# A change to a kernel

A Trainium2 kernel in raw Bass. Each change is traced through the code before it is run; then its result is given, and at the end why.

## The inputs

From the reference program:

~~~python
kernel_name = 'mk_gnn_resnorm_d1_gnn_r64_a62aba'
_drawn_inputs = setup_inputs
def setup_inputs(seed: int=0):
    np.random.seed(seed)
    _w = jnp.asarray
    def _rec_inputs():
        import jax
        import jax.numpy as jnp
        _gk = jax.random.key(seed)
        x = -0.0003713 + 1 * jax.random.normal(jax.random.fold_in(_gk, 1), (100000, 128), jnp.float32)
        src = jax.random.randint(jax.random.fold_in(_gk, 2), (50000,), 0, 100000, jnp.int32)
        dst = jnp.minimum((100000 * jax.random.uniform(jax.random.fold_in(_gk, 3), (50000,)) ** 2.0).astype(jnp.int32), 99999)
        _o = jnp.argsort(dst, stable=True)
        src = src[_o]
        dst = dst[_o]
        edge_attr_64 = 0.000155561 + 1.00019 * jax.random.normal(jax.random.fold_in(_gk, 11), (50000, 64), jnp.float32)
        return (x, src, dst, edge_attr_64)
    x, src, dst, edge_attr_64 = _rec_inputs()
    def _L0_gnn_setup():
        import jax, jax.numpy as jnp
        import numpy as np
        N, E, D, ED = (100000, 9375, 128, 64)
        RMS_EPS = 1.1920929e-07
        DEG_POWER = 0.5
        key = jax.random.key(seed)
        ks = jax.random.split(key, 12)
        s = 0.05
        return {'x': jax.random.normal(ks[0], (N, D), jnp.float32), 'edge_index': jax.random.randint(ks[1], (2, E), 0, N, jnp.int32), 'edge_attr': jax.random.normal(ks[2], (E, ED), jnp.float32), 'W1n': jax.random.normal(ks[3], (D, D), jnp.float32) * s, 'b1n': jnp.zeros((D,), jnp.float32), 'W2n': jax.random.normal(ks[4], (D, D), jnp.float32) * s, 'b2n': jnp.zeros((D,), jnp.float32), 'W1e': jax.random.normal(ks[5], (ED, D), jnp.float32) * s, 'b1e': jnp.zeros((D,), jnp.float32), 'W2e': jax.random.normal(ks[6], (D, D), jnp.float32) * s, 'b2e': jnp.zeros((D,), jnp.float32), 'gin_eps': jnp.float32(0.0), 'rms_w': jnp.ones((D,), jnp.float32)}
    _L0_gnn_all = _L0_gnn_setup()
    _L0_gnn_in = {k: v for k, v in _L0_gnn_all.items() if k in ('W1n', 'b1n', 'W2n', 'b2n', 'W1e', 'b1e', 'W2e', 'b2e', 'gin_eps', 'rms_w')}
    del _L0_gnn_all
    return {'x': x, 'src': src, 'dst': dst, 'edge_attr_64': edge_attr_64, 'L0_gnn_W1n': _L0_gnn_in['W1n'], 'L0_gnn_b1n': _L0_gnn_in['b1n'], 'L0_gnn_W2n': _L0_gnn_in['W2n'], 'L0_gnn_b2n': _L0_gnn_in['b2n'], 'L0_gnn_W1e': _L0_gnn_in['W1e'], 'L0_gnn_b1e': _L0_gnn_in['b1e'], 'L0_gnn_W2e': _L0_gnn_in['W2e'], 'L0_gnn_b2e': _L0_gnn_in['b2e'], 'L0_gnn_gin_eps': _L0_gnn_in['gin_eps'], 'L0_gnn_rms_w': _L0_gnn_in['rms_w']}
def setup_inputs(seed=0):
    import zlib
    import numpy as np
    out = dict(_drawn_inputs(seed))
    spreads = {'L0_gnn_b1n': (0.0, 0.413),
     'L0_gnn_b2n': (0.0, 0.1),
     'L0_gnn_b1e': (0.0, 2.0),
     'L0_gnn_b2e': (0.0, 2.0),
     'L0_gnn_rms_w': (1.0, 0.2)}
    factors = {'edge_attr_64': 6.833, 'L0_gnn_W1e': 6.826, 'L0_gnn_W2e': 5.415}
    for name, (base, spread) in spreads.items():
        noise = np.random.default_rng([zlib.crc32(name.encode()), seed]).standard_normal(out[name].shape)
        drawn = base * np.exp(spread * noise) if base else spread * noise
        out[name] = jnp.asarray(drawn.astype(out[name].dtype))
    for name, factor in factors.items():
        out[name] = (out[name] * factor).astype(out[name].dtype)
    return out
~~~

## The kernel

This version passes the check below. Parts that the changes do not touch are left out, as marked.

~~~python
import concourse.bass as bass
from concourse import mybir
from contextlib import ExitStack
class Count:
    def __init__(self, i, per, base, first=1, last=2):
        self.i, self.per, self.base, self.first, self.last = i, per, base, first, last
    def __add__(self, k):
        return Count(self.i, self.per, self.base + k, self.first, self.last)
    def __sub__(self, k):
        return Count(self.i, self.per, self.base - k, self.first, self.last)
    def __mul__(self, k):
        return Count(self.i, self.per * k, self.base * k, self.first, self.last)
# ... lines 13 to 15 left out
    def below(self, limit):
        lo, hi = self.per * self.first + self.base, self.per * (self.last - 1) + self.base
        assert hi < limit or lo >= limit
        return hi < limit
    def value(self):
        return self.i * self.per + self.base if self.base >= 0 else self.i * self.per - -self.base
def build(nc, x, src, dst, edge_attr, W1n, b1n, W2n, b2n, W1e, b1e, W2e, b2e, gin_eps, rms_w, out):
# ... lines 23 to 28 left out
    P = 128
    N, D = x.shape
    E, ED = edge_attr.shape
# ... lines 32 to 34 left out
    TB = 4
    W = TB * P
    G = 7
    T = -(-E // (P * G * 2 * TB)) * G * 2 * TB
    TG = T // G
    SEG = P * TG
    BATCHES = T // TB
    GB = TG // TB
# ... lines 43 to 47 left out
    XS = 34
# ... lines 49 to 51 left out
    CHUNK = 14
    STAGES = 3
    CHUNKS = T // CHUNK
# ... lines 55 to 61 stand in the diff
    LOW = 2 * P
# ... lines 63 to 69 stand in the diff
    HIGHS = -(-N // KEYS)
    DIGIT = 2048
    CANDS = -(-E // DIGIT)
    COLS = HIGHS + CANDS
    assert COLS <= W // 2 and 2 * HIGH <= HIGHS * KCH and HIGH <= W and DIGIT * CANDS < 65504
    assert E < 65504 and (N + P) * 2 < 2 ** 24
# ... lines 76 to 78 left out
    SPB = BN // TB
    BROWS = BN * P
    BLOCKS = -(-N // BROWS)
    LASTC = (N - (BLOCKS - 1) * BROWS) // P
    assert 0 < LASTC < BN and NREM
    STEPS = SPB * BLOCKS
    XR, AR = 4, 4
    RR, ZR = 4, 16
# ... lines 87 to 94 stand in the diff
    spill_d = nc.dram_tensor("sums_scratch", (P, T, D), f32)
    with ExitStack() as ctx:
        def sb(name, shape, dt=f32):
            return ctx.enter_context(nc.sbuf_tensor(name, shape, dt))
        def sem(name):
            return ctx.enter_context(nc.semaphore(name))
        def sems(name, n):
            return [sem(f"{name}{i}") for i in range(n)]
        ident = sb("ident", [P, P])
# ... lines 104 to 124 left out
        bias = sb("bias", [P, 2, TB, D], bf16)
# ... lines 126 to 131 left out
        def sb(name, shape, dt=f32):
            return counting.enter_context(nc.sbuf_tensor(name, shape, dt))
        hi_i = sb("hi_i", [P, T], i32)
        lo_i = sb("lo_i", [P, T], i32)
        src_key_i = sb("src_key_i", [P, T], i32)
        src_top_i = sb("src_top_i", [P, T], i32)
        counting.close()
        listing = ctx.enter_context(ExitStack())
        def sb(name, shape, dt=f32):
            return listing.enter_context(nc.sbuf_tensor(name, shape, dt))
# ... lines 142 to 144 left out
        def sb(name, shape, dt=f32):
            return ctx.enter_context(nc.sbuf_tensor(name, shape, dt))
        staged = sb("staged", [P, STAGES, CHUNK, D])
        persistent, early = ctx, ctx.enter_context(ExitStack())
        def sb(name, shape, dt=f32):
            return early.enter_context(nc.sbuf_tensor(name, shape, dt))
        xs = sb("xs", [P, XS, TB, D])
        zeros = sb("zeros", [P, BN, D])
        dst_x = sb("dst_x", [P, G, TG + 2], i32)
        dst_hi = sb("dst_hi", [P, T])
        dst_step = sb("dst_step", [P, T])
        dst_low = sb("dst_low", [P, BATCHES])
        src_key = sb("src_key", [P, T])
        gidx_i = sb("gidx_i", [P, G, TG], i32)
        dst_f = sb("dst_f", [P, G, TG + 2])
        high_b = sb("high_b", [BATCHES, W], f16)
# ... lines 161 to 172 left out
        src_x = sb("src_x", [P, T], i32)
        src_top = sb("src_top", [P, T])
        cont = sb("cont", [P, T])
        length = sb("length", [P, T])
        deg = sb("deg", [P, DR, TB])
        root = sb("root", [P, 2, TB])
        ds = sb("ds", [P, 2, TB])
        digits = sb("digits", [P, KCH, COLS], f16)
        ea = sb("ea", [P, ER, 2 * TB, ED])
        highq = sb("highq", [P, ER, 2 * W], f16)
        stepping = early.enter_context(ExitStack())
        def sb(name, shape, dt=f32):
            return stepping.enter_context(nc.sbuf_tensor(name, shape, dt))
        steps = sb("steps", [P, CS, TB, LOW], f16)
        stepping.close()
        def sb(name, shape, dt=f32):
            return early.enter_context(nc.sbuf_tensor(name, shape, dt))
        picks = sb("picks", [P, 2, KCH, W], f16)
        summing = early.enter_context(ExitStack())
        def sb(name, shape, dt=f32):
            return summing.enter_context(nc.sbuf_tensor(name, shape, dt))
        oh_hi = sb("oh_hi", [P, CS, TB, HIGH], f16)
        cnt = sb("cnt", [P, 2, HIGH])
        cnt_i = sb("cnt_i", [P, 2, HIGH], i32)
        digit_i = sb("digit_i", [P, 2, HIGH], i32)
        change = sb("change", [P, P])
        corner = sb("corner", [P, 2, P])
        ones_f = sb("ones_f", [P, P])
# ... lines 201 to 205 left out
        cand_new = sb("cand_new", [P, CANDS])
        cand_own = sb("cand_own", [P, CANDS])
        cand_len = sb("cand_len", [P, CANDS])
        cand_len_i = sb("cand_len_i", [P, CANDS], i32)
        cand_low_i = sb("cand_low_i", [P, CANDS], i32)
        summing.close()
        def sb(name, shape, dt=f32):
            return early.enter_context(nc.sbuf_tensor(name, shape, dt))
        sums = sb("sums", [P, SUMP, 2 * TB, D])
        picked = sb("picked", [P, TB, COLS], f16)
        weights = sb("weights", [P, 2, TB, D])
        eaT = sb("eaT", [ED, 2, W])
        he = sb("he", [P, 2, W])
        msg = sb("msg", [P, 2, TB, D])
        early.close()
        def sb(name, shape, dt=f32):
            return persistent.enter_context(nc.sbuf_tensor(name, shape, dt))
        xn = sb("xn", [P, XR, BN, D])
# ... lines 224 to 244 left out
        ps = [ctx.enter_context(nc.psum_tensor(f"bank{i}", [P, 512], f32)) for i in range(8)]
        src_padded = sem("src_padded")
        dst_padded = sem("dst_padded")
        src_first = sem("src_first")
        src_rest = sem("src_rest")
        dst_in = sem("dst_in")
# ... lines 251 to 253 left out
        wts_in = sem("wts_in")
        bias_in = sem("bias_in")
        consts = sem("consts")
        ident_s = sem("ident_s")
# ... lines 258 to 262 left out
        dst_set = sem("dst_set")
        dst_cols = sem("dst_cols")
        src_parts = sem("src_parts")
        src_cols = sem("src_cols")
        high_turned = sem("high_turned")
        high_ready = sem("high_ready")
        high_out = sem("high_out")
        high_hot = sem("high_hot")
        steps_ready = sem("steps_ready")
        counted = sem("counted")
        cnt_ready = sem("cnt_ready")
        cnt_turned = sem("cnt_turned")
        digits_ready = sem("digits_ready")
        cand_in = sem("cand_in")
        cand_found = sem("cand_found")
        cand_summed = sem("cand_summed")
# ... lines 279 to 283 left out
        xs_in = sems("xs_in", XS)
# ... lines 285 to 294 left out
        eaT_done = sem("eaT_done")
        eaT_ready = sem("eaT_ready")
# ... lines 297 to 308 left out
        xn_in = sems("xn_in", XR)
# ... lines 310 to 321 left out
        xsc_ready = sem("xsc_ready")
# ... lines 323 to 332 left out
        fin_ready = sem("fin_ready")
# ... lines 334 to 340 left out
        def at(n):
            return n.value() if isinstance(n, Count) else n
        def need(eng, s, value):
            if isinstance(value, Count):
                assert value.per * value.first + value.base > 0
            if not (isinstance(value, int) and value <= 0):
                eng.wait_ge(s, at(value))
        def apart(eng, passed):
            eng.sem_inc(passed, 1)
        def run(eng, total, unroll, step, tail=0, peel=0):
            rounds = total // unroll - peel
            for n in range(unroll):
                step(n, n % unroll)
            with eng.Fori(1, rounds) as i:
                for u in range(unroll):
# ... lines 356 to 364 stand in the diff
            def looped(lo, hi):
# ... lines 366 to 383 stand in the diff
            if not isinstance(n, int) or n < STEPS + 4:
                return [(n - lag, u - lag)] if live(n - lag, STEPS) else []
            def reached(i):
                return min(STEPS + 4 - lag + 2 * (i - STEPS - 4), i - near)
            return [(m, m) for m in range(reached(n), min(reached(n + 1), STEPS))]
# ... lines 389 to 398 left out
        WEIGHTS = 8
# ... lines 400 to 402 left out
        DST_DMAS = G + 2
# ... lines 404 to 415 left out
        def store_step(eng, B, o, k):
            c, w = k * TB, min(TB, LASTC - k * TB)
            eng.wait_ge(fin_dve, SPB + k + 1)
            eng.wait_ge(fin_last, B * SPB + min(k + 1, SPB - 1))
            eng.dma_start(block_rows(out, B)[:, c:c + w, :], on[:, o, c:c + w, :]).then_inc(out_sent[o], 16)
        @block.sync
        def _(sp):
            def src_rows(lo, hi, s, n, landed):
                sp.dma_start(src_x[lo:hi, s * TG:s * TG + n],
                             bass.AP(src.tensor, (G - 1 - s) * SEG + lo * TG, [[TG, hi - lo], [1, n]])).then_inc(landed, 16)
            src_rows(0, ROWS, 0, TG, src_first)
            sp.wait_ge(src_padded, 1)
            src_rows(ROWS, FULL_P, 0, TG, src_first)
            src_rows(FULL_P, FULL_P + 1, 0, LAST_T, src_first)
# ... lines 430 to 435 stand in the diff
                    need(sp, agg_zeroed[k % ZERO_AHEAD], 16 * (k // ZERO_AHEAD))
                    sp.dma_start(ag_zero[:, c:c + w, :], zeros[:, 0:w, :]).then_inc(agg_zeroed[k % ZERO_AHEAD], 16)
            zero(0, 2)
            for o, i in ((w1e[:, :], W1e), (w2e[:, :], W2e), (w1n[:, :], W1n), (w2n[:, :], W2n),
# ... lines 440 to 443 left out
                sp.dma_start(o, i).then_inc(wts_in, 16)
# ... lines 445 to 451 left out
            sp.wait_ge(high_ready, 1)
            sp.dma_start(key_d[:].rearrange("(b c) -> b c", c=W), high_b[:, :]).then_inc(high_out, 16)
# ... lines 454 to 459 left out
            def edge_loads(q):
                s, first, v = q * 2 // GB, q * 2 * TB % TG, pair_rows(q)
                def rows(lo, hi, n):
                    sp.dma_start(ea[lo:hi, q % ER, 0:n, :].rearrange("p t d -> p (t d)"),
                                 bass.AP(edge_attr.tensor, ((G - 1 - s) * SEG + lo * TG + first) * ED,
                                         [[TG * ED, hi - lo], [1, n * ED]])).then_inc(ea_in[q % ER], 16)
# ... lines 466 to 496 left out
            sp.wait_ge(msg_ready, 2 * XS + SPB * XR)
# ... lines 498 to 511 left out
            for B in range(BLOCKS + OUT_LAG):
# ... lines 513 to 516 left out
                if XR <= B < BLOCKS:
                    sp.wait_ge(z_ready, (B - XR + 1) * SPB)
# ... lines 519 to 525 left out
                elif C >= 0:
                    sp.wait_ge(fin_ready, (C + 1) * SPB)
# ... lines 528 to 531 left out
            for o in range(OR):
                blocks = len(range(o, BLOCKS, OR))
                sp.wait_ge(out_sent[o], 16 * (blocks + SPB * int((BLOCKS - 1) % OR == o)))
        @block.gpsimd
        def _(pool):
            pool.memset(src_x[ROWS:P, 0:TG], 0).then_inc(src_padded, 1)
            pool.wait_ge(src_padded, 1)
            pool.memset(ident[:, :], 0.0).then_inc(consts, 1)
            pool.memset(low_m[:, :], 1.0).then_inc(consts, 1)
            pool.memset(up_m[:, :], 1.0).then_inc(consts, 1)
            pool.iota(iota_i[:, :], pattern=[[1, HIGH]], base=0, channel_multiplier=0).then_inc(consts, 1)
            pool.wait_ge(consts, 3)
            pool.affine_select(out=ident[:, :], in_=ident[:, :], compare_op=ALU.not_equal, fill=1.0, base=0,
                               pattern=[[-1, P]], channel_multiplier=1).then_inc(ident_s, 1)
            pool.iota(key_i[:, :], pattern=[[P, KCH]], base=0, channel_multiplier=1).then_inc(consts, 1)
            pool.iota(gidx_i[:, :, :], pattern=[[-SEG, G], [1, TG]], base=(G - 1) * SEG + 1, channel_multiplier=TG
                      ).then_inc(consts, 1)
            pool.iota(block_i[:, :], pattern=[[-BROWS, BLOCKS]], base=N - BROWS, channel_multiplier=0).then_inc(consts, 1)
            pool.iota(fin_no_i[:, :], pattern=[[1, 1]], base=N, channel_multiplier=1).then_inc(consts, 1)
            pool.affine_select(out=low_m[:, :], in_=low_m[:, :], compare_op=ALU.is_gt, fill=0.0, base=0,
                               pattern=[[-1, P]], channel_multiplier=1).then_inc(consts, 1)
# ... lines 553 to 563 stand in the diff
                    pool.wait_ge(src_rest, 16 * (G - 1))
                pool.indirect_dma_start(out=xs[:, b % XS, j, :], out_offset=None, in_=x,
                                        in_offset=bass.IndirectOffsetOnAxis(ap=src_x[:, t:t + 1], axis=0)
                                        ).then_inc(xs_in[b % XS], 16)
# ... lines 568 to 590 left out
            def join(s):
# ... lines 592 to 598 left out
                pool.indirect_dma_start(out=agg_rows, out_offset=bass.IndirectOffsetOnAxis(ap=fin_i[:, s:s + 1], axis=0),
                                        in_=joined[:, s, :], in_offset=None, bounds_check=N + P - 1,
                                        oob_is_err=True, compute_op=ALU.add).then_inc(group_done, 16)
# ... lines 602 to 605 left out
            pool.wait_ge(src_first, 48)
# ... lines 607 to 614 left out
            for t in range(T):
                scatter_on(t)
            join(G - 1)
# ... lines 618 to 624 stand in the diff
                    apart(pool, pool_passed)
                    for j in range(TB):
                        last = pool.tensor_scalar(xsc[:, s % 2, j, :], xn[:, xsl, h + j, :], rms[:, s, j:j + 1], 1.0,
# ... lines 628 to 637 stand in the diff
                        tiles = ()
                    if h == 0:
                        pool.wait_ge(mean_ready, at(B + 1))
                        pool.wait_ge(rstd_ready, at(B + 1))
                        need(pool, out_sent[o], B // OR * 16)
                        apart(pool, pool_passed)
                    for j in tiles:
                        last = pool.tensor_scalar(on[:, o, h + j, :], z[:, v, j, :],
                                                  neg_mean[:, v // SPB, h + j:h + j + 1],
# ... lines 647 to 653 stand in the diff
                act.dma_start(dst_x[lo:hi, s, first:first + n],
                              bass.AP(dst.tensor, (G - 1 - s) * SEG + lo * TG + first - 1, [[TG, hi - lo], [1, n]])
                              ).then_inc(dst_in, 16)
# ... lines 657 to 659 left out
            for s in range(1, G - 1):
                dst_rows(0, P, s, 0, TG + 2)
            dst_rows(0, 1, G - 1, 1, TG + 1)
# ... lines 663 to 684 stand in the diff
                act.activation(eaT[:, u % 2, :], ps[2][0:ED, :], ACT.Copy).then_inc(eaT_ready, 1)
            def edge_step(b):
                m, r = b - 3, (b - 3) % 2
                if 0 <= m < BATCHES:
                    act.wait_ge(root_ready, m + 1)
                    need(act, weighed, m - 1)
                    act.activation(ds[:, r, :], root[:, r, :], ACT.Copy, scale=eps_inv[:, 0:1]).then_inc(ds_ready, 1)
                if b < BATCHES:
                    act.wait_ge(h_done, b + 1)
                    need(act, m_done, b - 1)
                    act.activation(he[:, b % 2, :], ps[3][:, :], ACT.Relu, bias=b1e_c[:, 0:1]).then_inc(h_ready, 1)
                if 0 <= m < BATCHES:
                    act.wait_ge(msg_ready, m + 1)
                    act.wait_ge(ds_ready, m + 1)
                    need(act, summed, (m - 1) * TB)
                    for j in range(TB):
                        last = act.activation(weights[:, r, j, :], msg[:, r, j, :], ACT.Copy,
                                              scale=ds[:, r, j:j + 1])
# ... lines 703 to 710 left out
                if b >= GB + JOIN_STEP and (b - JOIN_STEP) % GB == 0:
                    s = (b - JOIN_STEP) // GB - 1
                    act.wait_ge(tails_summed, s + 1)
                    act.activation(joined[:, s, :], ps[3][:, 0:D], ACT.Copy).then_inc(joined_ready, 1)
            act.wait_ge(eps_ready, 1)
            act.wait_ge(wts_in, 16 * WEIGHTS)
# ... lines 717 to 719 left out
            def root_variance(k, c):
                act.wait_ge(variance_ready, at(k + 1))
# ... lines 722 to 724 left out
            def node_step(n, u):
                m, v, s = n - 6, (u - 6) % ZR, (u - 6) % 4
                if live(m, STEPS):
                    act.wait_ge(ssq_ready, at(m + 1))
# ... lines 729 to 732 left out
                if live(m, STEPS):
                    act.wait_ge(cT_done, at(m + 1))
                    need(act, hn_done, m - 1)
                    act.activation(cT[:, s, :], ps[s][:, :], ACT.Copy).then_inc(cT_ready, 1)
                m, s = n - 3, (u - 3) % 2
                if live(m, STEPS):
                    act.wait_ge(hn_done, at(m + 1))
                    need(act, o_done, m - 1)
                    act.activation(hn[:, s, :], ps[2 + s][:, :], ACT.Relu, bias=b1n_c[:, 0:1]).then_inc(hn_ready, 1)
# ... lines 742 to 748 left out
                if live(m, STEPS):
                    act.wait_ge(res_ready, at(m + 1))
                    if s == 0:
                        need(act, variance_ready, m // SPB - 3)
                    for j in range(TB):
                        last = act.activation(squares[:, j, :], res[:, s, j, :], ACT.Square,
                                              accum_out=ssq[:, v // SPB, s * TB + j:s * TB + j + 1])
# ... lines 756 to 762 stand in the diff
                    for j in range(TB - share, TB):
                        last = act.activation(on[:, o, h + j, :], z[:, v, j, :], ACT.Identity,
                                              bias=offset[:, v // SPB, h + j:h + j + 1],
                                              scale=rstd[:, v // SPB, h + j:h + j + 1])
                    if share:
# ... lines 768 to 772 left out
        def _(dve):
            done = [0]
            def link(ins):
                done[0] += 1
                ins.then_inc(dchain, 1)
                dve.wait_ge(dchain, done[0])
            dve.memset(dst_x[:, :, :], NO_NODE).then_inc(dst_padded, 1)
# ... lines 780 to 782 left out
            link(dve.memset(ln_eps[:, :], LN_EPS * RMS_EPS))
            def by_group(tile):
                return tile[:, :].rearrange("p (g t) -> p g t", t=TG)
            dve.wait_ge(dst_in, DST_DMAS * 16)
            dve.tensor_scalar(by_group(hi_i), dst_x[:, :, 1:TG + 1], 8, None, ALU.arith_shift_right)
            link(dve.tensor_scalar(by_group(lo_i), dst_x[:, :, 1:TG + 1], LOW - 1, None, ALU.bitwise_and))
# ... lines 789 to 806 stand in the diff
                yield
                dve.tensor_tensor(new_g, here, before, ALU.not_equal)
                yield
# ... lines 810 to 849 left out
                dve.tensor_scalar(thr_i[:, :], thr_f[:, :], 16.0, None, ALU.mult).then_inc(thr_ready, 1)
                yield
                dve.wait_ge(consts, 11)
# ... lines 853 to 878 left out
            def make_joins():
                dve.wait_ge(ends_turned, 1)
                tail = dst_f[:, :, TG:TG + 1]
# ... lines 882 to 925 left out
                dve.memset(ones_f[:, :], 1.0).then_inc(cand_found, 1)
                yield
                tail = dst_f[:, :, TG]
# ... lines 929 to 957 left out
                dve.wait_ge(wts_in, 16 * WEIGHTS)
# ... lines 959 to 973 left out
            def count_step(b):
                s = b % CS
                need(dve, counted, b - CS + 1)
                for j in range(TB):
                    t = b * TB + j
                    if j < TB - 1:
                        dve.tensor_scalar(oh_hi[:, s, j, :], iota_h[:, :], dst_hi[:, t:t + 1], None,
                                          ALU.is_equal).then_inc(high_hot, 1)
                    else:
                        dve.tensor_scalar(steps[:, s, j, :], iota_h[:, 0:LOW], dst_low[:, b:b + 1], 0.5,
                                          ALU.is_ge, ALU.subtract)
                        dve.tensor_scalar(oh_hi[:, s, j, :], iota_h[:, :], dst_hi[:, t:t + 1], 2.0,
                                          ALU.is_equal, ALU.mult).then_inc(high_hot, 1)
                    if j % (TB // OPS) == 0 and LISTS_AT <= b:
                        next(lists if b < JOINS_AT else joins, None)
            for b in range(BATCHES):
# ... lines 990 to 995 stand in the diff
            dve.tensor_tensor(change[:, 1:P], ident[:, 1:P], ident[:, 0:P - 1], ALU.subtract)
            dve.tensor_copy(change[:, 0:1], ident[:, 0:1])
            link(dve.memset(corner[:, :, :], 0.0))
            dve.tensor_copy(corner[:, 0, 0:1], ident[:, P - 1:P])
            dve.tensor_scalar(corner[:, 1, 0:1], ident[:, P - 1:P], -1.0, None, ALU.mult)
            dve.wait_ge(counted, BATCHES)
            dve.tensor_copy(cnt[:, 0, :], ps[0][:, 0:HIGH])
            dve.tensor_copy(cnt[:, 1, :], ps[1][:, 0:HIGH]).then_inc(cnt_ready, 1)
            def pick_column(b, c):
                return dve.tensor_scalar(picks[:, b % 2, c, :], highq[:, b // 2 % ER, b % 2 * W:(b % 2 + 1) * W], key_no[:, c:c + 1], None, ALU.is_equal)
            def pick_columns(b):
                dve.wait_ge(highq_in[0], 16)
                for c in range(KCH):
                    last = pick_column(b, c)
# ... lines 1010 to 1017 stand in the diff
            dve.wait_ge(cnt_turned, 1)
            dve.tensor_scalar(cnt_i[:, 0, :], ps[4][:, 0:HIGH], 0.5, 0.25, ALU.mult, ALU.add)
            link(dve.tensor_scalar(cnt_i[:, 1, :], ps[5][:, 0:HIGH], 0.5, 0.25, ALU.mult, ALU.add))
            link(dve.tensor_scalar(digit_i[:, :, :], cnt_i[:, :, :], DIGIT - 1, None, ALU.bitwise_and))
# ... lines 1022 to 1027 left out
            last.then_inc(digits_ready, 1)
# ... lines 1029 to 1038 left out
            def floor_degrees(b):
                dve.wait_ge(deg_picked, b + 1)
                dve.scalar_tensor_tensor(deg[:, b % DR, :], deg[:, b % DR, :], 1.0, length[:, b * TB:(b + 1) * TB],
                                         ALU.max, ALU.mult).then_inc(deg_floored, 1)
# ... lines 1043 to 1045 left out
            def sum_tile(b, j):
# ... lines 1047 to 1054 left out
                dve.scalar_tensor_tensor(sums[:, q, k, :], sums[:, (q - (k == 0)) % SUMP, (k - 1) % (2 * TB), :],
                                         cont[:, t:t + 1], weights[:, b % 2, j, :],
                                         ALU.mult, ALU.add).then_inc(summed, 1)
            def messages(b):
                s = b % 2
                dve.wait_ge(xs_in[b % XS], (b // XS + 1) * 16 * TB)
                dve.wait_ge(m_done, b + 1)
                need(dve, weighed, b - 1)
                dve.tensor_tensor(msg[:, s, :, :].rearrange("p j d -> p (j d)"), ps[4 + s][:, :],
                                  xs[:, b % XS, :, :].rearrange("p j d -> p (j d)"), ALU.add).then_inc(msg_ready, 1)
# ... lines 1065 to 1095 left out
            def invert_spread(k, c):
                dve.wait_ge(spread_ready, at(k + 1))
                need(dve, fin_last, (k - 3) * SPB)
                dve.reciprocal(rstd[:, c, :], spread[:, c % 2, :]).then_inc(rstd_ready, 1)
            def set_offset(k, c):
                dve.wait_ge(rstd_ready, at(k + 1))
                dve.tensor_tensor(offset[:, c, :], neg_mean[:, c, :], rstd[:, c, :], ALU.mult
                                  ).then_inc(offset_ready, 1)
            def part_means(k, c):
                dve.wait_ge(parts_ready, at(k + 1))
                dve.scalar_tensor_tensor(between[:, c % 2, :], apart2[:, c % 2, :], 32.0, apart2[:, c % 2, :],
                                         ALU.mult, ALU.mult).then_inc(between_ready, 1)
# ... lines 1108 to 1110 left out
            def sum_parts(k, c):
                dve.wait_ge(between_ready, at(k + 1))
                dve.tensor_tensor(total[:, c % 2, :], between[:, c % 2, :], within[:, c % 2, :], ALU.add
                                  ).then_inc(total_ready, 1)
            def set_variance(k, c):
                dve.wait_ge(total_ready, at(k + 1))
                need(dve, spread_ready, k - 1)
                dve.scalar_tensor_tensor(variance[:, c % 2, :], ssq[:, c, :], LN_EPS, total[:, c % 2, :],
                                         ALU.mult, ALU.add).then_inc(variance_ready, 1)
# ... lines 1120 to 1123 left out
            def node_step(n, u):
                m, s = n - 4, (u - 4) % RR
                if live(m, STEPS):
                    _, xsl, _, h = place(m, u - 4)
                    dve.wait_ge(o_done, at(m + 1))
                    need(dve, ssq_ready, m - RR + 1)
                    need(dve, q_ready, m - RR + 1)
                    dve.tensor_tensor(res[:, s, :, :].rearrange("p j d -> p (j d)"), ps[4 + s % 2][:, :],
                                      xn[:, xsl, h:h + TB, :].rearrange("p j d -> p (j d)"),
                                      ALU.add).then_inc(res_ready, 1)
# ... lines 1134 to 1136 left out
                if u % SPB == 0 and live(k, BLOCKS):
                    dve.wait_ge(stats_ready, at((k + 1) * SPB))
# ... lines 1139 to 1143 left out
                if live(m, STEPS):
                    dve.wait_ge(res_ready, at(m + 1))
                    need(dve, z_ready, m)
                    dve.tensor_tensor(ps[7][:, :], res[:, s, :, :].rearrange("p j d -> p (j d)"), ps[6][:, :],
                                      ALU.mult).then_inc(q_ready, 1)
                m, v = n - 8, (u - 8) % ZR
                if live(m, STEPS):
                    dve.wait_ge(z_ready, at(m + 1))
# ... lines 1152 to 1159 left out
                if u % SPB == 1 and live(k, BLOCKS) and not late(k):
                    invert_spread(k, c)
                    if isinstance(k, int) and k == BLOCKS - 3:
                        set_offset(k, c)
                k, c = (n - 18) // SPB, ((u - 18) // SPB) % 4
                if u % SPB == 2 and live(k, BLOCKS) and not late(k) and not (isinstance(k, int) and k == BLOCKS - 3):
                    set_offset(k, c)
# ... lines 1167 to 1173 stand in the diff
                    need(dve, fin_ready, m - ZR + 1)
                    need(dve, fin_last, m - ZR + 1)
                    for j in range(TB):
# ... lines 1177 to 1184 stand in the diff
                    dve.tensor_tensor(z[:, v, :, :].rearrange("p j d -> p (j d)"), ps[7][:, :],
# ... lines 1186 to 1192 stand in the diff
                        need(dve, out_sent[o], B // OR * 16)
                    dve.tensor_scalar(on[:, o, h, :], z[:, v, 0, :], neg_mean[:, v // SPB, h:h + 1],
                                      rstd[:, v // SPB, h:h + 1], ALU.add, ALU.mult).then_inc(fin_ready, 1)
                m, v = n - 16, (u - 16) % ZR
                if late(m // SPB) and m < STEPS:
# ... lines 1198 to 1200 left out
                    for j in (0, 1) if B == BLOCKS - 1 else (2,):
                        last = dve.tensor_scalar(on[:, o, h + j, :], z[:, v, j, :],
                                                 neg_mean[:, v // SPB, h + j:h + j + 1],
                                                 rstd[:, v // SPB, h + j:h + j + 1], ALU.add, ALU.mult)
                    last.then_inc(fin_dve, 1)
            for q in range(2):
                dve.wait_ge(spilled[q], 16 * len(range(q, PAIRS, 2)))
# ... lines 1208 to 1219 stand in the diff
                    pe.wait_ge(high_hot, b * TB + j + 1)
                    pe.wait_ge(steps_ready, b * (TB - 1) + min(j + 1, TB - 1))
                    first, end = b == 0 and j == 0, b == BATCHES - 1 and j == TB - 1
                    for half in range(2):
                        last = pe.matmul(ps[half][:, 0:HIGH], steps[:, s, j, half * P:(half + 1) * P], oh_hi[:, s, j, :],
                                         start=first, stop=end)
                last.then_inc(counted, 1)
            def turn_rows():
                pe.wait_ge(high_ready, 1)
                pe.wait_ge(ends_ready, 1)
                for k in range(3):
                    for s in range(G):
# ... lines 1232 to 1251 stand in the diff
                        last = pe.matmul(count_bank(b, tile), picks[:, s, c, tile * P:(tile + 1) * P], digits[:, c, :],
                                         start=c == 0, stop=c == KCH - 1)
                last.then_inc(second_counted if half else first_counted, 1)
# ... lines 1255 to 1260 left out
            def edge_step(b, u):
                s, r = u % 2, (u - 1) % 2
                if live(b, BATCHES):
                    pe.wait_ge(eaT_ready, at(b + 1))
                    need(pe, h_ready, b)
                    need(pe, joined_ready, (b - 1 - JOIN_STEP) // GB)
                    pe.matmul(ps[3][:, :], w1e[:, :], eaT[:, s, :], start=True, stop=True).then_inc(h_done, 1)
# ... lines 1268 to 1271 left out
                if live(b - 1, BATCHES):
# ... lines 1273 to 1275 left out
                    pe.wait_ge(h_ready, at(b))
# ... lines 1277 to 1284 left out
            def join_tails(s, b):
                q, k = ((s + 1) * TG - 1) // (2 * TB) % SUMP, ((s + 1) * TG - 1) % (2 * TB)
                pe.wait_ge(summed, (s + 1) * TG)
                pe.wait_ge(h_ready, min(b + 1, BATCHES))
                pe.matmul(ps[3][:, 0:D], same[:, s, :], sums[:, q, k, :], start=True, stop=True
                          ).then_inc(tails_summed, 1)
# ... lines 1291 to 1298 stand in the diff
            pe.wait_ge(deg_picked, BATCHES)
            pe.wait_ge(joined_ready, G)
            def node_step(n, u):
                m, s = n - 4, (u - 4) % 2
                if live(m, STEPS):
# ... lines 1304 to 1306 left out
                    pe.wait_ge(hn_ready, at(m + 1))
# ... lines 1308 to 1312 left out
                if live(m, STEPS):
                    B, xsl, asl, h = place(m, u - 1)
                    pe.wait_ge(xn_in[xsl], at(block_loads(B, XR)))
# ... lines 1316 to 1321 left out
                    else:
                        pe.wait_ge(ag_in[asl], at(ag_landed(B, asl)))
# ... lines 1324 to 1328 left out
                if live(m, STEPS):
                    pe.wait_ge(cT_ready, at(m + 1))
                    need(pe, hn_ready, m - 1)
                    pe.matmul(ps[2 + s][:, :], w1n[:, :], cT[:, s, :], start=True, stop=True).then_inc(hn_done, 1)
# ... lines 1333 to 1351 left out
~~~

## The check

Each version is built for the chip and then run in the instruction-level simulator with its race detector on. The run must end, and the outputs must be finite and agree with the reference within bounds. A version can fail by a data race, a semaphore race, a deadlock, NaN or inf, wrong values, a read of memory that it has not written, or a refusal by the build. The simulator fills memory that was never written with NaN and refuses most reads of bytes that still belong to an earlier tile.

## Change 1, to the kernel above

~~~diff
--- before.py
+++ after.py
@@ -55,7 +55,7 @@
     assert TG % CHUNK == 0 and T % CHUNK == 0
     DR = 4
     JOIN_STEP = 5
-    JOIN_AT = 8
+    JOIN_AT = 2
     ROWS = FULL_P // 32 * 32
     SKIP = 1000000.0
     BIG = 65536.0
@@ -63,7 +63,7 @@
     HIGH = -(-N // LOW)
     HIGH += HIGH % 2
     CS = 4
-    LISTS_AT, TURN_AT, JOINS_AT, OPS = 3, 36, 42, 2
+    KEYS_AT, KEYS_TURN_AT, LISTS_AT, TURN_AT, JOINS_AT, OPS = 1, 3, 8, 40, 46, 2
     CHUNK_BITS = 2
     KCH = 1 << CHUNK_BITS
     KEYS = KCH * P
@@ -87,8 +87,8 @@
     OUT_LAG = 6
     OR = 4
     SPLIT = BLOCKS - 4
-    ALONE = 128
-    assert ALONE % (SPB * XR) == 0 and ALONE <= SPLIT * SPB
+    MIX_ALONE, END_ALONE = 120, 104
+    assert MIX_ALONE <= SPLIT * SPB and END_ALONE <= SPLIT * SPB
     agg_d = nc.dram_tensor("agg_scratch", (N + P, D), f32)
     agg_rows = agg_d[:, :]
     key_d = nc.dram_tensor("src_key_scratch", (T * P,), f16)
@@ -356,9 +356,11 @@
                     step(Count(i, unroll, u, 1, rounds), u)
             for n in range(rounds * unroll, total + tail):
                 step(n, n % unroll)
-        def run_nodes(eng, step, tail, begin=0):
+        def run_nodes(eng, step, tail, alone_too=True):
             unroll = SPB * XR
-            rounds, alone = STEPS // unroll, ALONE // unroll
+            rounds = STEPS // unroll
+            first = min(MIX_ALONE + 6, END_ALONE + 16) // unroll
+            then = -(-max(MIX_ALONE + 7, END_ALONE + 20) // unroll)
             def written(lo, hi):
                 for n in range(lo, hi):
                     step(n, n % unroll)
@@ -366,18 +368,20 @@
                 with eng.Fori(lo, hi) as i:
                     for u in range(unroll):
                         step(Count(i, unroll, u, lo, hi), u)
-            if begin == 0 and alone > 3:
+            if alone_too:
                 written(0, 3 * unroll)
-                looped(3, alone)
-                written(ALONE, ALONE + 2 * unroll)
-            else:
-                written(begin, ALONE + 2 * unroll)
-            looped(alone + 2, rounds)
+                looped(3, first)
+            written(first * unroll, then * unroll)
+            looped(then, rounds)
             written(rounds * unroll, STEPS + tail)
-        def solo(m):
-            return m < ALONE if isinstance(m, int) else m.below(ALONE)
         def live(n, total):
             return not isinstance(n, int) or 0 <= n < total
+        def below(m, limit):
+            return m < limit if isinstance(m, int) else m.below(limit)
+        def mixed_alone(m):
+            return below(m, MIX_ALONE)
+        def ended_alone(m):
+            return below(m, END_ALONE)
         def late(B):
             return isinstance(B, int) and B >= BLOCKS - 2
         def scaled_steps(n, u, lag, near):
@@ -430,6 +434,7 @@
             for s in range(1, G):
                 src_rows(0, P, s, TG, src_rest)
             sp.wait_ge(zero_set, 1)
+            sp.wait_ge(dst_in, DST_DMAS * 16)
             def zero(first, last):
                 for k in range(first, min(last, ZERO_TILES)):
                     c, w = k * BN, min(BN, NPP - k * BN)
@@ -553,11 +558,8 @@
             pool.affine_select(out=up_m[:, :], in_=up_m[:, :], compare_op=ALU.is_gt, fill=0.0, base=0,
                                pattern=[[1, P]], channel_multiplier=-1).then_inc(consts, 1)
             pool.memset(ones_b[:, :], 1.0).then_inc(consts, 1)
-            COUNT_LEAD = 16
             def gather(t):
                 b, j = t // TB, t % TB
-                if j == 0 and b < XS:
-                    need(pool, counted, min(BATCHES, t - COUNT_LEAD))
                 if j == 0 and b >= XS:
                     pool.wait_ge(msg_ready, b - XS + 1)
                 if t == TG:
@@ -618,7 +620,7 @@
             pool.wait_ge(group_done, 16 * G)
             def node_step(n, u):
                 m, s = n - 6, (u - 6) % 4
-                if live(m, STEPS) and not solo(m):
+                if live(m, STEPS) and not mixed_alone(m):
                     _, xsl, _, h = place(m, u - 6)
                     pool.wait_ge(rms_ready, at(m + 1))
                     need(pool, z_ready, m - 1)
@@ -628,10 +630,10 @@
                                                   ALU.mult, ALU.mult)
                     last.then_inc(xsc_ready, 1)
                 for m, w in scaled_steps(n, u, 18, 15):
-                    if solo(m):
+                    if ended_alone(m):
                         continue
-                    if isinstance(m, int) and m == ALONE:
-                        pool.wait_ge(fin_ready, ALONE)
+                    if isinstance(m, int) and m == END_ALONE:
+                        pool.wait_ge(fin_ready, END_ALONE)
                     v, B, o, h = w % ZR, m // SPB, (w // SPB) % OR, (w % SPB) * TB
                     tiles = range(TB - 1 if not isinstance(B, int) or B < SPLIT else 2)
                     if isinstance(B, int) and B == BLOCKS - 1:
@@ -647,7 +649,7 @@
                                                   rstd[:, v // SPB, h + j:h + j + 1], ALU.add, ALU.mult)
                     if tiles:
                         last.then_inc(fin_ready, 1)
-            run_nodes(pool, node_step, 15, ALONE)
+            run_nodes(pool, node_step, 15, alone_too=False)
         @block.scalar
         def _(act):
             def dst_rows(lo, hi, s, first, n):
@@ -663,22 +665,25 @@
             dst_rows(1, P, G - 1, 0, TG + 2)
             act.wait_ge(consts, 4)
             act.activation(iota_h[:, :], iota_i[:, :], ACT.Copy).then_inc(iota_set, 1)
-            act.wait_ge(src_parts, 1)
-            act.activation(src_key[:, :], src_key_i[:, :], ACT.Copy).then_inc(src_cols, 1)
-            act.activation(src_top[:, :], src_top_i[:, :], ACT.Copy).then_inc(src_cols, 1)
-            act.wait_ge(high_turned, 1)
-            act.activation(high_b[:, :], ps[2][0:BATCHES, :], ACT.Copy).then_inc(high_ready, 1)
-            act.wait_ge(dst_in, DST_DMAS * 16)
-            act.activation(dst_f[:, :, :], dst_x[:, :, :], ACT.Copy).then_inc(dst_set, 1)
             act.wait_ge(dst_cols, 1)
             act.wait_ge(iota_set, 1)
-            def count_step(b, u):
-                s = u % CS
+            def count_step(b):
+                s = b % CS
                 need(act, counted, b - CS + 1)
                 for j in range(TB - 1):
                     act.activation(steps[:, s, j, :], iota_h[:, 0:LOW], ACT.Sign,
-                                   bias=dst_step[:, bass.ds(at(b * TB + j), 1)]).then_inc(steps_ready, 1)
-            run(act, BATCHES, CS, count_step)
+                                   bias=dst_step[:, b * TB + j:b * TB + j + 1]).then_inc(steps_ready, 1)
+            for b in range(BATCHES):
+                count_step(b)
+                if b == KEYS_AT:
+                    act.wait_ge(src_parts, 1)
+                    act.activation(src_key[:, :], src_key_i[:, :], ACT.Copy).then_inc(src_cols, 1)
+                    act.activation(src_top[:, :], src_top_i[:, :], ACT.Copy).then_inc(src_cols, 1)
+                if b == KEYS_AT + 2:
+                    act.activation(dst_f[:, :, :], dst_x[:, :, :], ACT.Copy).then_inc(dst_set, 1)
+                if b == KEYS_AT + 3:
+                    act.wait_ge(high_turned, 1)
+                    act.activation(high_b[:, :], ps[2][0:BATCHES, :], ACT.Copy).then_inc(high_ready, 1)
             def take_inputs(b, u):
                 act.wait_ge(eaT_done, at(b + 1))
                 need(act, h_done, b - 1)
@@ -756,7 +761,7 @@
                     last.then_inc(ssq_ready, 1)
                 for m, w in scaled_steps(n, u, 20, 16):
                     v, B, o, h = w % ZR, m // SPB, (w // SPB) % OR, (w % SPB) * TB
-                    share = 3 if solo(m) else 1 if not isinstance(B, int) or B < SPLIT else 2 if B < BLOCKS - 2 else 1 if B < BLOCKS - 1 else 2 if m < STEPS - 1 else 0
+                    share = 3 if ended_alone(m) else 1 if not isinstance(B, int) or B < SPLIT else 2 if B < BLOCKS - 2 else 1 if B < BLOCKS - 1 else 2 if m < STEPS - 1 else 0
                     act.wait_ge(offset_ready, at(B + 1))
                     if h == 0:
                         need(act, out_sent[o], B // OR * 16)
@@ -789,18 +794,14 @@
             dve.tensor_copy(dst_hi[:, :], hi_i[:, :])
             dve.tensor_copy(dst_low[:, :], lo_i[:, :].rearrange("p (b j) -> p b j", j=TB)[:, :, TB - 1])
             dve.tensor_scalar(dst_step[:, :], lo_i[:, :], -1.0, 0.5, ALU.mult, ALU.add).then_inc(dst_cols, 1)
-            dve.wait_ge(src_first, 48)
-            dve.wait_ge(src_rest, 16 * (G - 1))
-            dve.tensor_scalar(src_key_i[:, :], src_x[:, :], KEYS - 1, None, ALU.bitwise_and)
-            dve.tensor_scalar(src_top_i[:, :], src_x[:, :], 7 + CHUNK_BITS, None, ALU.arith_shift_right).then_inc(src_parts, 1)
             dve.wait_ge(iota_set, 1)
             dve.wait_ge(dst_cols, 1)
-            dve.wait_ge(src_cols, 2)
-            dve.wait_ge(consts, 11)
-            dve.wait_ge(dst_set, 1)
             here, before, after = dst_f[:, :, 1:TG + 1], dst_f[:, :, 0:TG], dst_f[:, :, 2:TG + 2]
             gidx_g, far_g, sca_g, eqn_g, new_g, fst_g, start_g, left_g, keep_g = [by_group(t) for t in temps]
             def make_lists():
+                dve.wait_ge(src_cols, 2)
+                dve.wait_ge(consts, 11)
+                dve.wait_ge(dst_set, 1)
                 dve.tensor_copy(gidx_g, gidx_i[:, :, :])
                 yield
                 dve.memset(keep[:, :], 1.0)
@@ -990,6 +991,12 @@
                 if b == TURN_AT:
                     for _ in lists:
                         pass
+                if b == KEYS_AT:
+                    dve.wait_ge(src_first, 48)
+                    dve.wait_ge(src_rest, 16 * (G - 1))
+                    dve.tensor_scalar(src_key_i[:, :], src_x[:, :], KEYS - 1, None, ALU.bitwise_and)
+                    dve.tensor_scalar(src_top_i[:, :], src_x[:, :], 7 + CHUNK_BITS, None, ALU.arith_shift_right
+                                      ).then_inc(src_parts, 1)
                 count_step(b)
             for _ in joins:
                 pass
@@ -1010,8 +1017,8 @@
                 last.then_inc(picks_ready, 1)
             pick_columns(0)
             dve.wait_ge(cand_summed, 1)
-            dve.tensor_scalar(cand_len_i[:, :], ps[2][:, 0:CANDS], 0.25, None, ALU.add)
-            link(dve.tensor_tensor(cand_new[:, :], cand_new[:, :], ps[2][:, 0:CANDS], ALU.mult))
+            dve.tensor_scalar(cand_len_i[:, :], ps[6][:, 0:CANDS], 0.25, None, ALU.add)
+            link(dve.tensor_tensor(cand_new[:, :], cand_new[:, :], ps[6][:, 0:CANDS], ALU.mult))
             link(dve.tensor_scalar(cand_low_i[:, :], cand_len_i[:, :], 65536 - DIGIT, None, ALU.bitwise_and))
             link(dve.tensor_copy(cand_len[:, :], cand_low_i[:, :]))
             link(dve.scalar_tensor_tensor(cand_len[:, :], cand_new[:, :], 0.0, cand_len[:, :], ALU.is_gt, ALU.mult))
@@ -1167,7 +1174,7 @@
                 chain(n, u, 12, 0, True, part_means)
                 chain(n, u, 14, 2, True, invert_spread)
                 m, v = n - 7, (u - 7) % ZR
-                if live(m, STEPS) and solo(m):
+                if live(m, STEPS) and mixed_alone(m):
                     _, xsl, _, h = place(m, u - 7)
                     dve.wait_ge(rms_ready, at(m + 1))
                     dve.wait_ge(q_ready, at(m + 1))
@@ -1177,8 +1184,8 @@
                         last = dve.scalar_tensor_tensor(z[:, v, j, :], xn[:, xsl, h + j, :], rms[:, v % 4, j:j + 1],
                                                         ps[7][:, j * D:(j + 1) * D], ALU.mult, ALU.add)
                     last.then_inc(z_ready, 1)
-                if live(m, STEPS) and not solo(m):
-                    dve.wait_ge(xsc_ready, at(m + 1 - ALONE))
+                if live(m, STEPS) and not mixed_alone(m):
+                    dve.wait_ge(xsc_ready, at(m + 1 - MIX_ALONE))
                     dve.wait_ge(q_ready, at(m + 1))
                     need(dve, fin_ready, m - ZR + 1)
                     need(dve, fin_last, m - ZR + 1)
@@ -1186,7 +1193,7 @@
                                       xsc[:, v % 2, :, :].rearrange("p j d -> p (j d)"), ALU.add).then_inc(z_ready, 1)
                 chain(n, u, 12, 0, True, sum_parts)
                 m, v = n - 18, (u - 18) % ZR
-                if live(m, STEPS) and solo(m):
+                if live(m, STEPS) and ended_alone(m):
                     B, o, h = m // SPB, (v // SPB) % OR, (v % SPB) * TB
                     if h == 0:
                         dve.wait_ge(rstd_ready, at(B + 1))
@@ -1208,12 +1215,6 @@
             run_nodes(dve, node_step, 16)
         @block.tensor
         def _(pe):
-            pe.wait_ge(ident_s, 1)
-            pe.wait_ge(src_cols, 1)
-            for j in range(TB):
-                last = pe.transpose(ps[2][0:BATCHES, j * P:(j + 1) * P],
-                                    src_key[:, :].rearrange("p (b j) -> p j b", j=TB)[:, j, :], ident[:, :])
-            last.then_inc(high_turned, 1)
             def count_step(b):
                 s = b % CS
                 for j in range(TB):
@@ -1232,20 +1233,24 @@
                         last = pe.transpose(ps[ROW_BANKS[k][s // TB]][:, s % TB * P:(s % TB + 1) * P], rows_b[:, k, s, :],
                                             ident[:, :])
                 last.then_inc(ends_turned, 1)
+            def turn_keys():
+                pe.wait_ge(ident_s, 1)
+                pe.wait_ge(src_cols, 1)
+                for j in range(TB):
+                    last = pe.transpose(ps[2][0:BATCHES, j * P:(j + 1) * P],
+                                        src_key[:, :].rearrange("p (b j) -> p j b", j=TB)[:, j, :], ident[:, :])
+                last.then_inc(high_turned, 1)
             for b in range(BATCHES):
+                if b == KEYS_TURN_AT:
+                    turn_keys()
                 if b == TURN_AT:
                     turn_rows()
                 count_step(b)
             pe.wait_ge(cand_found, 1)
-            pe.matmul(ps[2][:, 0:CANDS], ones_f[:, :], cand_own[:, :], start=True, stop=True).then_inc(cand_summed, 1)
-            pe.wait_ge(cnt_ready, 1)
-            pe.matmul(ps[4][:, 0:HIGH], change[:, :], cnt[:, 0, :], start=True, stop=False)
-            pe.matmul(ps[4][:, 0:HIGH], corner[:, 0, :], cnt[:, 1, :], start=False, stop=True)
-            pe.matmul(ps[5][:, 0:HIGH], change[:, :], cnt[:, 1, :], start=True, stop=False)
-            pe.matmul(ps[5][:, 0:HIGH], corner[:, 1, :], cnt[:, 0, :], start=False, stop=True).then_inc(cnt_turned, 1)
-            pe.wait_ge(wts_in, 16 * WEIGHTS)
+            pe.matmul(ps[6][:, 0:CANDS], ones_f[:, :], cand_own[:, :], start=True, stop=True).then_inc(cand_summed, 1)
             def pick_counts(b, s, half):
                 pe.wait_ge(picks_ready, b + 1)
+                pe.wait_ge(digits_ready, 1)
                 need(pe, deg_picked if half else first_picked, b - 1)
                 for tile in range(half * TB // 2, (half + 1) * TB // 2):
                     for c in range(KCH):
@@ -1291,8 +1296,13 @@
             pe.wait_ge(consts, 11)
             pe.wait_ge(bias_ready, 1)
             pe.wait_ge(lists_ready, 1)
-            pe.wait_ge(digits_ready, 1)
             turn_inputs(0, 0)
+            pe.wait_ge(cnt_ready, 1)
+            pe.matmul(ps[4][:, 0:HIGH], change[:, :], cnt[:, 0, :], start=True, stop=False)
+            pe.matmul(ps[4][:, 0:HIGH], corner[:, 0, :], cnt[:, 1, :], start=False, stop=True)
+            pe.matmul(ps[5][:, 0:HIGH], change[:, :], cnt[:, 1, :], start=True, stop=False)
+            pe.matmul(ps[5][:, 0:HIGH], corner[:, 1, :], cnt[:, 0, :], start=False, stop=True).then_inc(cnt_turned, 1)
+            pe.wait_ge(wts_in, 16 * WEIGHTS)
             for b in range(BATCHES + JOIN_STEP + 1):
                 edge_step(b, b)
             pe.wait_ge(msg_ready, BATCHES)
~~~

### Trace

1. Hunks in order.
- Constants: JOIN_AT 8→2; KEYS_AT=1, KEYS_TURN_AT=3, LISTS_AT=8, TURN_AT=40, JOINS_AT=46; ALONE splits into MIX_ALONE=120 and END_ALONE=104.
- `run_nodes` gets new ranges and predicates `mixed_alone` and `ended_alone`.
- SP waits on `dst_in` before zeroing.
- Pool loses the `counted` throttle in `gather`; its node phase follows the two new limits.
- ACT's counting loop is unrolled, with `src_key`, `src_top`, `dst_f` and `high_b` copied inside it.
- DVE moves `src_key_i`/`src_top_i` to b=1, and three waits into `make_lists`. The candidate sums move from ps[2] to ps[6].
- DVE node phase: two limits, with `xsc_ready` based on MIX_ALONE.
- PE: key transposes move to b=3. The count-turning matmuls move behind `turn_inputs(0, 0)`. The `digits_ready` wait moves into `pick_counts`.

2. Sizes. T = 7·7·8 = 392, TG=56, BATCHES=98, GB=14. BN's line is left out; the asserts fit BN=16, giving SPB=4, BLOCKS=49, LASTC=13 and STEPS=196. LOW=256, HIGH=392, KCH=4, HIGHS=196, CANDS=25, COLS=221.

3. `run_nodes`, on that BN: unroll 16, first = min(126,120)//16 = 7, then = ceil(127/16) = 8. Steps 0..47 are written, 48..111 looped, 112..127 written, 128..191 looped. In the first loop n-18 is at most 93 and n-7 at most 104, below 104 and 120 respectively. In the second, n-20 ≥ 108 and n-6 ≥ 122. `below` never straddles. Pool starts at n=112, and its first owned steps are m=104 at n=122 and m=120 at n=126. Neither is skipped.

4. Can `fin_ready` be met by mixed increments? DVE increments it for m=0..103, the last at n=121. Pool starts with `pool.wait_ge(fin_ready, END_ALONE)`, 104. The two producers are ordered. Tiles: alone, DVE takes 0 and ACT takes 1..3; afterwards Pool takes 0..2 and ACT takes 3. Every tile is covered once.

5. `xsc_ready`: m=120 waits for 1, m=121 for 2. Pool mixes m=120 at n=126 and DVE consumes it at n=127. Between 104 and 119 DVE still writes z while Pool finishes; `pool.wait_ge(rstd_ready, at(B + 1))` follows the block's statistics. Reuse of z is held by `need(dve, fin_ready, m - ZR + 1)` and its `fin_last` twin.

6. Early memory: `counting` is closed before `listing`, so list temporaries can lie on `src_key_i`. Could the first list write, at b=8, hit ACT's read? The generator begins with `dve.wait_ge(src_cols, 2)`, and both ACT copies increment it. That also keeps `dst_f` safe, through `dst_set`.

7. Key cycle: DVE at b=1 waits for source DMAs, issued after Pool's `src_padded`. ACT copies after its batch 1, and PE transposes before batch 3. DVE's batch 4 needs `counted` 1, ACT's batch 4 the same; neither requires the later key work. PE's batch 3 needs `src_cols` 1, coming from ACT before its batch 2. ACT reads ps[2] after its batch 4, which needs only `counted` 1. No cycle. ps[2] is not one of the open accumulation banks 0 and 1.

8. Removed `counted` throttle: did it protect xs? Gathers for t=0..16 had a target of at most zero, so slots 0..4 were never guarded. It was pacing. SP's new `dst_in` wait depends on ACT's DMAs, whose printed predecessors need nothing from the zeroing. JOIN_AT's use is in left-out lines.

9. ps[6]: `pe.wait_ge(cand_found, 1)` precedes the matmul and DVE reads after `cand_summed`. Freeing ps[2] lets `turn_inputs(0, 0)` write ps[2] before the candidates are read. Whether row reads of ps[2] are done rests on `cand_found`, which `make_joins` increments behind left-out lines.

10. Now the removed `pe.wait_ge(digits_ready, 1)` before `turn_inputs(0, 0)`. That wait also stood behind everything ACT did on `eaT_done`: `take_inputs` waits for `eaT_done` and writes `eaT[:, u % 2, :]`. Where does eaT live? `summing.close()` returns the space of oh_hi through cand_low_i, and sums, picked, weights, eaT, he and msg are then allocated in its place.

11. Bytes from the start of `summing`: oh_hi 4·4·392·2 = 12544; cnt 3136, to 15680; cnt_i to 18816; digit_i to 21952; change to 22464; corner to 23488; ones_f to 24000; left-out tiles and the small candidate tiles follow. The new tiles: sums takes SUMP·4096, picked 1768, weights 4096, then eaT 4096. SUMP is left out. With 2, eaT is about 14056..18152, on cnt and cnt_i. With 3, about 18152..22248, on digit_i and change. With 4, about 22248..26344, on change, corner, ones_f and what follows it. The two `spilled` semaphores point to a small ring. SUMP would have to be above 4 to leave this range.

12. Order after the change: PE issues the ones_f matmul, then `turn_inputs(0, 0)`, and only then `pe.wait_ge(cnt_ready, 1)` and matmuls reading change, corner and cnt. ACT's `eaT_done` wait opens after the transposes. Its other printed waits, `eps_ready` and `wts_in`, name no digit work; lines 717 to 719 and the `eps_ready` increment are left out. Nothing printed orders ACT's eaT write after DVE's cnt_i/digit_i work or after PE's reads of change, corner and cnt. Formerly `digits_ready` did, through `cnt_turned` and DVE's chain.

13. Does the wait inside `pick_counts` repair this? It holds PE's picking matmuls and thereby `picked`, but `take_inputs(0)` needs only `eaT_done` 1. Also h for batch 0 can be made after `cnt_turned`; ACT then writes he, directly above eaT, with SUMP=2 at about 18152..22248 on digit_i, while DVE is still making digits. The printed part of `edge_step` waits on `eaT_ready`, not on `digits_ready`.

14. Engines run unsynchronized, so DVE, PE and ACT need a semaphore here. The Trainium skill's "Trainium Architecture" page calls unsynced access to the same memory a real hazard. PE queue order does not cover ACT's write.

15. Ranking: the node split, key move and bank 6 hold on the printed lines. The expected first fault is the reuse of `summing` bytes by eaT (then he), without the completion order that `digits_ready` gave. A data race is forecast; wrong degrees would be its effect. The remaining doubt is SUMP and the hidden ACT waits.

Verdict before the run: it fails with a data race (chance of passing: 35 in 100).

### Result

The version failed with a data race.

~~~text
RaceCondition: Single-core race (core 0)
WRITE(eaT) without proper synchronization with prior op WRITE(change) which is DVE instruction #624, but this WRITE is only synchronized with DVE instructions through #623.
Prior Instruction I-9413 : DVE TensorTensor out=[dt.float32@change_set+1:[[128, 128], [1, 127]]] in=[dt.float32@ident_set+1:[[128, 128], [1, 127]], dt.float32@ident_set:[[128, 128], [1, 127]]] op=AluOpType.subtract 
Current Instruction I-4788 : ACT Activation wait:S[eaT_done]>=1 out=[dt.float32@eaT_set:[[1024, 64], [1, 512]]] in=[dt.float32@bank2_set:[[512, 64], [1, 512]], 0, 1, 0] func=ActivationFunctionType.Copy  update:S[eaT_ready]++1
~~~

## Trying a fix

Steps 10 to 12 found it: DVE instruction #624 is the subtract that writes change, I-4788 is the ACT copy into eaT in take_inputs, and #623 bounds ACT's knowledge of DVE. ACT needs digits_ready before that copy; PE may keep turn_inputs(0, 0) early.

~~~diff
--- before.py
+++ after.py
@@ -686,4 +686,5 @@
                     act.activation(high_b[:, :], ps[2][0:BATCHES, :], ACT.Copy).then_inc(high_ready, 1)
             def take_inputs(b, u):
+                act.wait_ge(digits_ready, 1)
                 act.wait_ge(eaT_done, at(b + 1))
                 need(act, h_done, b - 1)
~~~

digits_ready follows DVE's writes to the closed tiles and its cnt_turned wait, so it also covers PE's reads. he follows eaT through h_done. No cycle shows: PE issues the count-turning matmuls before edge_step waits for eaT_ready. A second fault may remain in the earlier ps[2] write, the move to ps[6] or JOIN_AT, whose related lines are partly left out; that is the main doubt. Chance of passing: 80 in 100.

The patched version passed the check.

The pass confirms that the ACT wait closes the race and that neither bank 6 nor the early `ps[2]` write shows a second fault in the check; the patched version was not run on a chip. The wait cures the fault for `eaT`, and orders `he` as well. It gives up overlap between ACT's first `eaT` copy and DVE's digit work. After batch 0 it is already satisfied, so one wait before the first copy would serve.

## Why change 1 failed

The deciding rule, from the message and the code, is that reused bytes need a completion order, here a semaphore path between engines, from their previous accesses to the new write. Before the change, PE's wait for `digits_ready` ahead of `turn_inputs(0, 0)` supplied that path through `eaT_done`.

A chip would be exposed too. The Trainium skill's "Trainium Architecture" page calls unsynchronized access to the same memory a real hazard. DVE could overwrite `eaT`, or PE could read `eaT` data as `change`. Chip behaviour was not run.

The trace in hindsight. The forecast was right. Steps 10 to 12 decided it. The message's prior access is DVE's write of `change`; step 12 named DVE's `cnt_i`/`digit_i` work and PE's reads, which lack the same order.

Step 4 is false in "afterwards Pool takes 0..2 and ACT takes 3": on the guessed BN, from block 45 (`SPLIT`) through 46 Pool takes two tiles and ACT two, and the last blocks differ again.

Step 7 is false in "issued after Pool's `src_padded`" for the first source DMA: `src_rows(0, ROWS, 0, TG, src_first)` stands before `sp.wait_ge(src_padded, 1)`. The others follow it, and the finding of no cycle stands. Step 11 leaves out `cnt_i` for SUMP=3: `eaT` would start at about 18152, and `cnt_i` ends at 18816.

Steps 2 and 3 rested on a guessed BN; steps 11 to 13 rested on an unseen SUMP and unseen ACT waits. The message names the first `eaT` slot. By the byte count that slot misses `change` with SUMP=2 (about 14056..16104) and SUMP=3 (about 18152..20200), and meets it with SUMP=4 (about 22248..24296). The message also shows that no hidden wait ordered this pair.

The `he` exposure in step 13 was worked out for SUMP=2. With SUMP=4, `he` starts at about 26344, above the printed `summing` tiles up to `ones_f`, so the printed lines do not show a second fault there. The patched version leaves `he` in place and orders it as well.

To carry over. When a completion wait is moved later past work that triggers another engine, check every buffer that engine then writes against the allocations whose bytes it reuses. Each needs a completion order, such as a semaphore path, direct or through other engines, from the old tiles' last accesses, or separate space. One wait may serve several buffers, as it does here.
